# A change to a kernel

A Trainium2 kernel in raw Bass. Each change is traced through the code before it is run; then its result is given, and at the end why.

## The inputs

The reference program's inputs, by name, type and shape:

~~~text
L0_attn_x: float32 [2, 512, 512]
L0_attn_w_q: float32 [512, 512]
L0_attn_w_k: float32 [512, 512]
L0_attn_w_v: float32 [512, 512]
L0_attn_w_o: float32 [512, 512]
L0_ffn_gate_w: float32 [1376, 512]
L0_ffn_up_w: float32 [1376, 512]
L0_ffn_down_w: float32 [512, 1376]
L0_ffn_gate_scale: float32 []
L0_ffn_up_scale: float32 []
L0_ffn_down_scale: float32 []
L1_attn_in_proj_w: float32 [18560, 512]
L1_attn_conv_w: float32 [10240, 1, 4]
L1_attn_conv_b: float32 [10240]
L1_attn_dt_bias: float32 [128]
L1_attn_A_log: float32 [128]
L1_attn_D: float32 [128]
L1_attn_norm_w: float32 [8192]
L1_attn_out_w: float32 [512, 8192]
L1_ffn_lora_A: float32 [8, 16, 512]
L1_ffn_lora_B: float32 [8, 512, 16]
L1_ffn_W: float32 [512, 512]
L1_ffn_bias: float32 [512]
L1_ffn_lora_weights: float32 [8]
~~~

## The kernel

This version passes the check below. Parts that the changes do not touch are left out, as marked.

~~~python
from contextlib import ExitStack
import concourse.bass as bass
import numpy as np
from concourse import mybir
F32 = mybir.dt.float32
F32R = mybir.dt.float32r
ALU = mybir.AluOpType
ACT = mybir.ActivationFunctionType
AX = mybir.AxisListType
P = 128
B, L, D = 2, 512, 512
T = B * L
KT = D // P
# ... lines 14 to 18 left out
NB = 4
# ... lines 20 to 26 left out
H, HP, N, G = 128, 64, 128, 8
INTER = H * HP
CONV = INTER + 2 * G * N
CS = 128
NTOK = T // CS
NC = L // CS
HU = 8
CU = HU * HP // P
LN_EPS = 1e-5
# ... lines 36 to 55 left out
def after(eng, sem, value):
    if not isinstance(value, int) or value > 0:
        eng.wait_ge(sem, value)
class FeedMarks:
    def __init__(self, nc, ctx, name, raw_slots):
        self.arrived = [ctx.enter_context(nc.semaphore(f"{name}_arrived{s}")) for s in range(raw_slots)]
        self.hi_done = ctx.enter_context(nc.semaphore(f"{name}_hi_done"))
        self.lo_done = ctx.enter_context(nc.semaphore(f"{name}_lo_done"))
class Feed:
    def __init__(self, nc, ctx, name, slots, raw_slots, used, side="left", home=None, marks=None, halves=None):
        self.slots, self.raw_slots, self.used = slots, raw_slots, used
        self.begun = 0
        self.raw = home
        if home is None:
            self.raw = ctx.enter_context(nc.sbuf_tensor(f"{name}_raw", [P, raw_slots, 512], F32, side=side))
        if halves is None:
            halves = [ctx.enter_context(nc.sbuf_tensor(f"{name}_{n}", [P, slots, 512], F32R, side=side))
                      for n in ("hi", "lo")]
        self.hi, self.lo = halves
        marks = FeedMarks(nc, ctx, name, raw_slots) if marks is None else marks
        self.arrived, self.hi_done, self.lo_done = marks.arrived, marks.hi_done, marks.lo_done
    def begin(self, n, w, row):
        self.begun, self.w, self.row = n, w, row
    def begin_load(self, sp):
        for n in range(self.begun):
            self.load(sp, self.w, self.row + n, 0, n)
    def begin_hi(self, act):
        for n in range(self.begun):
            self.split_hi(act, 0, n, 0)
    def begin_lo(self, dve):
        for n in range(self.begun):
            self.split_lo(dve, 0, n)
    def load(self, sp, w, row, base, n):
        after(sp, self.lo_done, base + (n - self.raw_slots + 1))
        s = n % self.raw_slots
        sp.dma_start(self.raw[:, s, :], w[row]).then_inc(self.arrived[s], 16)
    def split_hi(self, act, base, n, rounds, scale=None):
        act.wait_ge(self.arrived[n % self.raw_slots], (rounds + 1) * 16)
        after(act, self.used, base + (n - self.slots + 1))
        src = self.raw[:, n % self.raw_slots, :]
        if scale is None:
            i = act.activation(self.hi[:, n % self.slots, :], src, ACT.Copy)
        else:
            i = act.activation(self.hi[:, n % self.slots, :], src, ACT.Copy, scale=scale)
        i.then_inc(self.hi_done, 1)
    def split_lo(self, dve, base, n, scale=None):
        dve.wait_ge(self.hi_done, base + (n + 1))
        hi = self.hi[:, n % self.slots, :].bitcast(F32)
        src = self.raw[:, n % self.raw_slots, :]
        lo = self.lo[:, n % self.slots, :]
        if scale is None:
            i = dve.tensor_tensor(lo, src, hi, ALU.subtract)
        else:
            i = dve.scalar_tensor_tensor(lo, src, scale, hi, ALU.mult, ALU.subtract)
        i.then_inc(self.lo_done, 1)
def product(pe, out, whi, wlo, xhi, xlo, start, stop):
# ... lines 112 to 203 stand in the diff
    def __init__(self, nc, ctx, h, qs, ks):
        sem = lambda n: ctx.enter_context(nc.semaphore(f"hid_{n}"))
        self.hi_done, self.lo_done = sem("hi_done"), sem("lo_done")
        self.h = h
        part = lambda x: x[:].rearrange("p n j t -> p n (j t)")
        self.hi, self.lo = part(qs), part(ks)
    def high(self, act, k):
        act.activation(self.hi[:, k % 2, :], self.h[:, k, :], ACT.Copy).then_inc(self.hi_done, 1)
    def low(self, dve, k):
        dve.wait_ge(self.hi_done, k + 1)
        dve.tensor_tensor(self.lo[:, k % 2, :], self.h[:, k, :], self.hi[:, k % 2, :].bitcast(F32), ALU.subtract
                          ).then_inc(self.lo_done, 1)
class Stacks:
    def __init__(self, nc, ctx, qs, ks):
        sem = lambda n: ctx.enter_context(nc.semaphore(f"stk_{n}"))
        sb = lambda n, s, d=F32: ctx.enter_context(nc.sbuf_tensor(f"stk_{n}", s, d))
        self.cleared, self.key_sum = sem("cleared"), sem("key_sum")
        self.row_sum, self.max_done, self.neg_done, self.neg_t = map(sem, "row_sum max_done neg_done neg_t".split())
        self.stacked = [sem(f"stacked{i}") for i in range(NB)]
        self.qs, self.ks = qs, ks
        self.vs = sb("vs", [P, 2, NC, HQ, 32])
        self.v = sb("v", [P, NTOK, D])
        self.neg_hi, self.neg_lo = sem("neg_hi"), sem("neg_lo")
        self.max_in = [sem(f"max_in{i}") for i in range(NB)]
        self.nmh = sb("nmh", [HQ * 4, 2, P], F32R)
        self.nml = sb("nml", [HQ * 4, 2, P], F32R)
        self.mx = sb("mx", [P, 2, HQ * 4])
        self.nm = sb("nm", [P, 2, HQ * 4])
# ... lines 232 to 234 left out
    def stack(self, sp, c, it, i):
        n = it * NB + i
        after(sp, self.key_sum, (n - NB + 1) * 16)
        r = it * P + i // 2 * 64
        for row, dst, side, part in ((0, self.qs, 0, 0), (1, self.qs, 0, 0), (2, self.qs, 0, 1),
                                     (0, self.ks, 1, 0), (1, self.ks, 1, 1), (2, self.ks, 1, 0)):
            for half in range(2):
                src = c.qk_rows[part, side, bass.ds(r + half * 2 * DK, 2 * DK), i % 2 * L:(i % 2 + 1) * L]
                at = half * HALF + row * DK
                sp.dma_start(dst[at:at + DK, i, :, :].bitcast(F32),
                             src.rearrange("(h d) t -> d h t", h=2)).then_inc(self.stacked[i], 16)
    def row_step(self, pe, rows, it, i, u, deep):
# ... lines 247 to 251 left out
        for half in range(2):
            at = slice(half * HALF, half * HALF + KSTACK)
            mm = pe.matmul(rows[:, u % deep, half, :], self.qs[at, i, u // 4, qt * P:(qt + 1) * P],
                           self.ks[at, i, u // 4, :], start=True, stop=True)
        mm.then_inc(self.row_sum, 1)
# ... lines 257 to 264 left out
    def turn(self, pe, c, ptr, it, i):
        n = it * NB + i
        pe.wait_ge(self.neg_done, n + 1)
        after(pe, self.neg_lo, n)
        pe.transpose(ptr[0:HQ * 4, 0:P], self.nm[:, i % 2, :], c.ident[:]).then_inc(self.neg_t, 1)
    def high(self, act, ptr, it, i):
        n = it * NB + i
        act.wait_ge(self.neg_t, n + 1)
        if not isinstance(it, int) or it > 0 or i >= 2:
            act.wait_ge(self.max_in[(i + 2) % NB], (it + (0 if i < 2 else 1)) * 4 * 16)
        act.activation(self.nmh[:, i % 2, :], ptr[0:HQ * 4, 0:P], ACT.Copy).then_inc(self.neg_hi, 1)
    def low(self, dve, ptr, it, i):
        n = it * NB + i
        dve.wait_ge(self.neg_hi, n + 1)
        if not isinstance(it, int) or it > 0 or i >= 2:
            dve.wait_ge(self.max_in[(i + 2) % NB], (it + (0 if i < 2 else 1)) * 4 * 16)
        dve.tensor_tensor(self.nml[:, i % 2, :], ptr[0:HQ * 4, 0:P], self.nmh[:, i % 2, :].bitcast(F32),
                          ALU.subtract).then_inc(self.neg_lo, 1)
    def neg_max(self, sp, it, i):
        n = it * NB + i
        sp.wait_ge(self.neg_lo, n + 1)
        for r, src in ((0, self.nmh), (1, self.nml)):
            for half in range(2):
                at = half * HALF + KSTACK + r
                sp.dma_start(self.qs[at:at + 1, i, :, :].bitcast(F32)
                             .rearrange("o j (q t) -> o (j q) t", q=4),
                             src[half * 8:half * 8 + 8, i % 2, :].bitcast(F32)).then_inc(self.max_in[i], 16)
    def negate(self, dve, it, i):
        n = it * NB + i
        dve.wait_ge(self.max_done, n * 8 + 8)
# ... lines 295 to 301 stand in the diff
        NR = 3
        parts_out = [sem(f"parts_out{i}") for i in range(NR)]
        qk_hi = ctx.enter_context(nc.sbuf_tensor("qk_hi", [P, NR, T], F32R))
# ... lines 305 to 310 stand in the diff
        v, S = st.v, feed.slots
        ptr = ps[:, 2, 0, :]
# ... lines 313 to 318 stand in the diff
        def _(sp):
            def parts(n):
                sp.wait_ge(qk_l, n + 1)
                for part, src in enumerate((qk_hi, qk_lo)):
                    sp.dma_start(c.qk_dram[part, n % 2 * KT + n // 2], src[:, n % NR, :].bitcast(F32)
                                 ).then_inc(parts_out[n % NR], 16)
                if n == 1:
# ... lines 326 to 333 stand in the diff
                if n >= S + 2:
                    parts(n - S - 2)
            for n in range(3 * KT - S - 2, nqk):
# ... lines 337 to 357 stand in the diff
                for k in range(KT):
                    if t == 0:
                        pe.wait_ge(feed.lo_done, nqk + k + 1)
                    s = (nqk + k) % S
                    mm = product(pe, pv[:, t % 2, :], xhi[:, k, t * P:(t + 1) * P],
                                 xlo[:, k, t * P:(t + 1) * P], feed.hi[:, s, :], feed.lo[:, s, :],
                                 k == 0, k == KT - 1)
                mm.then_inc(v_sum, 1)
                if t == 0:
                    pe.wait_ge(qk_l, nqk)
                for u in (2 * t, 2 * t + 1):
                    st.row_step(pe, ps, 0, u // 8, u % 8, 2)
                if t == HELD:
                    st.turn(pe, c, ptr, 0, 0)
        @block.scalar
        def _(act):
            def hi(n):
                act.wait_ge(tile_done, n + 1)
# ... lines 376 to 381 stand in the diff
                if n >= S:
                    hi(n - S)
            for t in range(NTOK):
                act.wait_ge(v_sum, t + 1)
                act.activation(v[:, t, :], pv[:, t % 2, :], ACT.Copy).then_inc(v_out, 1)
                if t == HELD:
                    st.high(act, ptr, 0, 0)
                    next_feed.begin_hi(act)
        @block.vector
        def _(dve):
            def lo(n):
                dve.wait_ge(qk_h, n + 1)
# ... lines 394 to 399 stand in the diff
                if n >= S:
                    lo(n - S)
            for i in range(2):
                for u in range(8):
                    st.maximum(dve, ps, 0, i, u, 2)
                    if (i, u) == (1, 1):
                        st.low(dve, ptr, 0, 0)
                st.negate(dve, 0, i)
def move_sums(sp, c, oe, out_moved, it, i):
    r = it * P + i // 2 * 64
    for j in range(HQ):
        for k in (1, 0):
            sp.dma_start(c.att_dram[k, bass.ds(r + j * DK, DK), i % 2 * L:(i % 2 + 1) * L],
                         oe[32 * j + DK * k:32 * j + DK * (k + 1), i % 2, :]
                         ).then_inc(out_moved[i % 2], 16)
def emit_attention(nc, c, w, xhi, xlo, st, hid, feed, tile_done, out_moved, oe):
    with ExitStack() as ctx:
        sem = lambda n: ctx.enter_context(nc.semaphore(f"att_{n}"))
        exp_done, pv_step, out_copied, v_staged = map(
            sem, "exp_done pv_step out_copied v_staged".split())
        h = hid.h
        half_done, tanh_done, evac_done, scale_set = map(sem, "half_done tanh_done evac_done scale_set".split())
        key_sum, stacked, qs, ks, vs, v = st.key_sum, st.stacked, st.qs, st.ks, st.vs, st.v
        neg_hi, neg_lo, max_in = st.neg_hi, st.neg_lo, st.max_in
        sb = lambda n, s, d=F32: ctx.enter_context(nc.sbuf_tensor(f"att_{n}", s, d))
        pt = sb("pt", [P, 2, HQ, L])
        scales = sb("scales", [P, 3])
        rows = ctx.enter_context(nc.psum_tensor("att_rows", [P, 1, 2, L], F32))
        keys = ctx.enter_context(nc.psum_tensor("att_keys", [P, 2, L], F32))
        pvs = ctx.enter_context(nc.psum_tensor("att_pv", [P, L], F32))
        ptr = ctx.enter_context(nc.psum_tensor("att_tr", [P, 512], F32))
        gu = ctx.enter_context(nc.psum_tensor("att_gu", [P, B, L], F32))
        block = ctx.enter_context(nc.Block())
# ... lines 433 to 451 left out
        def _(pool):
            def stage(it, i):
                n = it * NB + i
                after(pool, pv_step, (n - 1) * NC)
                src = v[:, i % 2 * NC:(i % 2 + 1) * NC, bass.ds(it * P + i // 2 * 64, 64)]
                pool.tensor_copy(vs[:, i % 2, :, :, 0:DK],
                                 src.rearrange("p t (h d) -> p t h d", h=HQ)).then_inc(v_staged, 1)
            def body(it, last):
                for i in range(NB):
                    stage(it, i)
                    for k in range(8):
                        for nn, half in ended(i * 8 + k, last):
                            if half == 0:
                                feed.split_lo(pool, it * (2 * PER), nn + 2)
            sweep(pool, body)
        @block.sync
        def _(sp):
# ... lines 469 to 493 left out
        def _(pe):
# ... lines 495 to 503 left out
            def pv(it, i, kt):
# ... lines 505 to 509 left out
                for j in range(HQ):
                    mm = pe.matmul(pvs[32 * j:32 * j + 32, :], vs[:, i % 2, kt, j, :],
                                   pt[:, kt % 2, j, :], start=(kt == 0), stop=(kt == NC - 1))
                mm.then_inc(pv_step, 1)
            def gate_up(it, m):
                nn, b, k, p = m // MM, m % MM // (MM // 2), m % (MM // 2) // 3, m % 3
                n = tile(it, nn)
                if k == 0 and p == 0:
                    if b == 0:
                        pe.wait_ge(feed.lo_done, n + 1)
# ... lines 520 to 522 left out
                mm = pe.matmul(gu[:, b, :], wlo if p == 0 else whi, alo if p == 1 else ahi,
                               start=(k == 0 and p == 0), stop=(k == KT - 1 and p == 2))
                if k == KT - 1 and p == 2:
                    mm.then_inc(half_done if b == 0 else tile_done, 1)
# ... lines 527 to 546 left out
        def _(dve):
            def out(it, i):
                n = it * NB + i
                dve.wait_ge(pv_step, n * NC + NC)
# ... lines 551 to 555 left out
            def inner(it, nn, b):
                n = tile(it, nn)
                dst = h[:, bass.ds(it * PER + nn // 2, 1), b * L:(b + 1) * L].rearrange("p j t -> p (j t)")
                if nn % 2 == 0:
                    dve.wait_ge(tanh_done, it * (2 * PER) + (nn + b + 1))
                    dve.scalar_tensor_tensor(dst, dst, 1.0, gu[:, b, :], ALU.add, ALU.mult).then_inc(evac_done, 1)
                else:
                    dve.wait_ge(half_done if b == 0 else tile_done, n + 1)
# ... lines 564 to 587 left out
            dve.tensor_scalar(scales[:, 0:1], sc(0), 0.5, None, ALU.mult).then_inc(scale_set, 1)
            dve.tensor_tensor(scales[:, 2:3], sc(1), sc(2), ALU.mult).then_inc(scale_set, 1)
            dve.wait_ge(scale_set, 2)
            dve.tensor_tensor(scales[:, 1:2], scales[:, 0:1], scales[:, 2:3], ALU.mult).then_inc(scale_set, 1)
# ... lines 592 to 595 left out
        def _(act):
# ... lines 597 to 628 left out
def emit_down(nc, c, w, xhi, xlo, hid, feed, tile_done, att_moved, oe, dt_feed, ssm_feed):
    with ExitStack() as ctx:
        sem = lambda n: ctx.enter_context(nc.semaphore(f"down_{n}"))
# ... lines 632 to 638 left out
        sb = lambda n, s, d=F32: ctx.enter_context(nc.sbuf_tensor(f"down_{n}", s, d))
# ... lines 640 to 644 left out
        stats = sb("stats", [P, NTOK, 6])
        mv = sb("mean_var", [P, NTOK, 2])
        rs = sb("rstd", [P, NTOK])
# ... lines 648 to 651 left out
        ps = ctx.enter_context(nc.psum_tensor("down_ps", [P, NTOK, D], F32))
        block = ctx.enter_context(nc.Block())
        FIRST = 2 * FT
        OUT = FIRST + FT
        tokens = lambda t: slice(t * CS, (t + 1) * CS)
        turned_tile = lambda t: ps[:, t, :].rearrange("p (k n) -> p k n", k=KT)
        @block.sync
        def _(sp):
# ... lines 660 to 687 left out
        def _(pe):
            for k in range(FT):
# ... lines 690 to 693 left out
                for t in range(NTOK):
                    mm = product(pe, ps[:, t, :], h_hi[:, k % 2, tokens(t)], h_lo[:, k % 2, tokens(t)],
                                 feed.hi[:, q, :], feed.lo[:, q, :], k == 0, False)
                mm.then_inc(tile_done, 1)
            def turn_norm(t):
                pe.wait_ge(scaled, t + 1)
                for k in range(KT):
                    mm = pe.transpose(turned_tile(t)[:, k, :], xn[:, t % 2, k * P:(k + 1) * P], c.ident[:])
                mm.then_inc(turned, 1)
            def turn_sum(t):
                pe.wait_ge(lo_done, t + 1)
                for k in range(KT):
                    mm = pe.transpose(turned_tile(t)[:, k, :], x1[:, t, k * P:(k + 1) * P], c.ident[:])
                mm.then_inc(x_turned, 1)
            for t in range(NTOK):
                for k in range(KT):
# ... lines 710 to 713 left out
                    mm = product(pe, ps[:, t, :], whi[:, tokens(t)], wlo[:, tokens(t)],
# ... lines 715 to 724 left out
        def _(act):
# ... lines 726 to 761 left out
        def _(dve):
# ... lines 763 to 795 left out
            def scale(t):
# ... lines 797 to 802 left out
            def low(t):
                dve.wait_ge(hi_done, t + 1)
                dve.tensor_tensor(xlo[:, :, tokens(t)], turned_tile(t), xhi[:, :, tokens(t)].bitcast(F32),
                                  ALU.subtract).then_inc(lo_done, 1)
# ... lines 807 to 813 left out
        def _(pool):
            for n in range(FIRST + 2, OUT):
                feed.split_lo(pool, 0, n)
            for k in range(KT):
                n = OUT + k
                pool.wait_ge(o_hi_done, k + 1)
                pool.tensor_tensor(o_lo[:, k, :], feed.raw[:, n % feed.raw_slots, :], o_hi[:, k, :].bitcast(F32),
                                   ALU.subtract).then_inc(feed.lo_done, 1)
            dt_feed.begin_lo(pool)
            ssm_feed.begin_lo(pool)
def emit_ssm(nc, c, w, xhi, xlo, feed, tile_done, dt_feed, dt_tile, semaphores, x_out):
    with ExitStack() as ctx:
        sem = lambda n: semaphores.enter_context(nc.semaphore(f"ssm_{n}"))
# ... lines 827 to 844 left out
        sb = lambda n, s: ctx.enter_context(nc.sbuf_tensor(f"ssm_{n}", s, F32))
# ... lines 846 to 876 left out
        pp = ctx.enter_context(nc.psum_tensor("ssm_pp", [P, 2, B, L], F32))
        p_y = ctx.enter_context(nc.psum_tensor("ssm_py", [P, 2, CU, CS], F32))
        p_state = ctx.enter_context(nc.psum_tensor("ssm_pstate", [P, CU * P], F32))
        p_turn = ctx.enter_context(nc.psum_tensor("ssm_turn", [P, CU * P], F32))
# ... lines 881 to 920 left out
        base = (bc[:, 0, :], bc[:, 1, :], xc[:, 0, 2, :], xc[:, 0, 3, :])
# ... lines 922 to 937 left out
        def slot(e):
            return pp[:, e % 2, :, :].rearrange("p b t -> p (b t)")
# ... lines 940 to 961 left out
        o.base, o.h_hi, o.h_lo = base, h_hi, h_lo
# ... lines 963 to 965 left out
        o.hi, o.lo = wide(xhi[:, 0:2, :]), wide(xhi[:, 2:4, :])
        o.g_hi, o.g_lo = xlo[:, 0:2, :], xlo[:, 2:4, :]
        o.rs = (feed.raw[:, 0:2, :].rearrange("p s n -> p (s n)"), *(xc[:, 1, k, :] for k in range(CU)),
                *(gt[:, 1, k, :] for k in range(CU - 1)))
# ... lines 970 to 992 left out
        block = ctx.enter_context(nc.Block())
# ... lines 994 to 997 left out
        def _(sp):
# ... lines 999 to 1083 left out
        def _(pe):
# ... lines 1085 to 1124 left out
            def turn(g, s):
                if s == 0:
                    pe.wait_ge(x_done, g * NCV + (CU + 2))
                if s == NTOK:
                    pe.wait_ge(x_done, g * NCV + NCV)
                after(pe, xp_done, g * NS + s)
                t = s % NTOK
                for ct in range(CU):
                    mm = pe.transpose(p_turn[:, ct * P:(ct + 1) * P],
                                      xc[:, s // NTOK, ct, t * CS:(t + 1) * CS], c.ident[:])
                mm.then_inc(turned, 1)
            def squares(unit):
                for b in range(B):
                    mm = pe.matmul(p_state[32 * b:32 * b + 32, :], c.ones[:, 0:32], sqs[:, unit, b * L:(b + 1) * L],
                                   start=True, stop=True)
                mm.then_inc(var_sum, 1)
            def scan(g, s):
# ... lines 1142 to 1163 left out
                for ct in range(CU):
# ... lines 1165 to 1170 left out
                    for r in range(2):
                        h = 2 * ct + r
                        mm = pe.matmul(p_y[r * HP:(r + 1) * HP, s % 2, ct, :], xp[:, s % 2, h * HP:(h + 1) * HP],
# ... lines 1174 to 1176 left out
            for b in range(B):
                for k in range(KT):
                    mm = product(pe, pp[:, 1, b, :], dt_feed.hi[:, 0, k * P:(k + 1) * P],
# ... lines 1180 to 1182 left out
            for e in range(FIRST):
# ... lines 1184 to 1186 left out
                if e in (DT_TURN, DT_TURN + 1):
                    pe.wait_ge(dt_dve, 5 + NTOK)
                    pe.wait_ge(dt_act, 4 + NTOK)
                    for i in range(4) if e == DT_TURN else range(4, 6):
# ... lines 1191 to 1193 left out
                        for q in range(NC):
                            t = i % 2 * NC + q
                            mm = pe.transpose(dt_bank(i)[:, q, :], src[:, t * CS:(t + 1) * CS], c.ident[:])
# ... lines 1197 to 1220 left out
        def _(act):
            def high(r):
                gg, rr = r
                feed.split_hi(act, gg * GT, rr, gg * (GT // feed.raw_slots) + rr // feed.raw_slots)
# ... lines 1225 to 1264 left out
            def lags(g, s):
# ... lines 1266 to 1270 left out
                for h in range(HU):
                    i = act.activation(sct[:, s % 2, h, :], cumb[:, s % 2, 0, h, :], ACT.Relu, scale=-1.0,
                                       bias=gpar[:, unit, 0, s % NTOK, h:h + 1])
# ... lines 1274 to 1297 left out
            for e in range(FIRST):
                if e == DT_EXP:
                    act.wait_ge(dt_dve, 5 + NTOK)
                    for t in range(NTOK):
                        act.activation(dl[:, t, :], cum[:, t, :], ACT.Exp, scale=-1.0,
                                       bias=cum[:, t, CS - 1:CS]).then_inc(dt_act, 1)
# ... lines 1304 to 1362 left out
        def _(dve):
# ... lines 1364 to 1442 left out
            for e in range(FIRST):
# ... lines 1444 to 1458 left out
                if e == DT_TURN + 1:
                    for i in range(6):
                        dve.wait_ge(dt_turned, i + 1)
                        for q in range(NC):
                            mv = dve.tensor_copy(par[:, :, i // 2, i % 2 * NC + q, :],
# ... lines 1464 to 1496 left out
        def _(pool):
# ... lines 1498 to 1537 left out
            def low(r):
                gg, rr = r
                feed.split_lo(pool, gg * GT, rr)
# ... lines 1541 to 1565 left out
class OutMarks:
    def __init__(self, nc, ctx):
        sem = lambda n: ctx.enter_context(nc.semaphore(f"out_{n}"))
        (self.tile_done, self.sq_in, self.eps_set, self.std, self.rstd, self.rstd_out, self.rstd_in, self.x_in,
         self.scaled, self.g_hi_done, self.g_lo_done, self.added, self.stored, self.sq_sum,
         self.base_added, self.rest_in, self.sums_done, self.lora_hi, self.lora_lo) = several = [sem(n) for n in (
            "tile_done sq_in eps_set std rstd rstd_out rstd_in x_in scaled g_hi_done g_lo_done added stored "
            "sq_sum base_added rest_in sums_done lora_hi lora_lo").split()]
        self.g_in = [sem(f"g_in{i}") for i in range(4)]
        self.feed = FeedMarks(nc, ctx, "out", 4)
        self.cleared = [*several, *self.g_in, *self.feed.arrived, self.feed.hi_done, self.feed.lo_done]
class OutHomes:
    pass
class Output:
    NR, NQ, NB = 4, 2, 2 * CU
    def __init__(self, nc, ctx, c, w, m, homes, x_out):
        self.c, self.w, self.m, self.o, self.x_out = c, w, m, homes, x_out
        self.feed = Feed(nc, ctx, "out", 4, 4, m.tile_done, home=homes.raw, marks=m.feed, halves=(homes.hi, homes.lo))
        sb = lambda n, s: ctx.enter_context(nc.sbuf_tensor(f"out_{n}", s, F32))
        self.sums = sb("sums", [P, T // P])
        self.halves = sb("halves", [P, 2, T // P])
        self.eps = sb("eps", [P, 1])
# ... lines 1588 to 1600 left out
    def first_rstd(self, sp):
        self.o.weights_split(sp)
        self.o.rstd_written(sp)
        sp.dma_start(self.o.rs[0], self.c.rs_dram[0].partition_broadcast(P)).then_inc(self.m.rstd_in, 16)
    def sync(self, sp, squares_out):
        c, m, o, NB = self.c, self.m, self.o, self.NB
# ... lines 1607 to 1609 left out
        for n in range(G * NB):
# ... lines 1611 to 1617 left out
            if g == 0 and j < G - 2:
                sp.dma_start(o.rs[j + 1], c.rs_dram[j + 1].partition_broadcast(P)).then_inc(m.rest_in, 16)
# ... lines 1620 to 1626 left out
            if n == NB:
                sp.wait_ge(m.rstd, 1)
                sp.dma_start(over_partitions(c.rs_dram[G - 1:G]), self.sums[:]).then_inc(m.rstd_out, 16)
            if n == 2 * NB:
                sp.wait_ge(m.rstd_out, 16)
                sp.dma_start(o.rs[G - 1], c.rs_dram[G - 1].partition_broadcast(P)).then_inc(m.rstd_in, 16)
            if n == (G - 1) * NB:
                sp.dma_start(o.x, c.x1_dram).then_inc(m.x_in, 16)
        done = 0
        for k, _, cols in o.pairs:
# ... lines 1637 to 1640 left out
    def tensor(self, pe, last_squares):
        m, o, NB, NQ, feed = self.m, self.o, self.NB, self.NQ, self.feed
# ... lines 1643 to 1653 left out
        pe.wait_ge(m.lora_lo, B)
# ... lines 1655 to 1664 left out
        for n in range(G * NB):
            pe.wait_ge(m.g_lo_done, n + 1)
            pe.wait_ge(feed.lo_done, n + 1)
            if n == 0:
# ... lines 1669 to 1672 left out
                gated(n, SQ).then_inc(m.tile_done, 1)
            elif n < G * NB - 1:
                for bank in (0, 2, 4, 6, 1, 3, 5, 7):
                    mm = gated(n, bank)
                mm.then_inc(m.tile_done, 1)
            else:
                for bank in range(8):
                    mm = gated(n, bank, True)
                    if bank in (1, 3, 5, 6, 7):
                        mm.then_inc(m.sums_done, 1)
    def high(self, act, n):
        norm_w = self.c.vec[:, V_NW + n:V_NW + n + 1]
        self.feed.split_hi(act, 0, n, n // self.feed.raw_slots, norm_w)
# ... lines 1686 to 1693 left out
    def scalar(self, act, copy_squares):
        m, NB = self.m, self.NB
        self.g_high(act, 0)
        for n in range(G * NB):
            if n > 0:
                self.high(act, n)
            if n == 4:
                act.wait_ge(m.eps_set, 1)
                act.wait_ge(m.sq_sum, 1)
                act.activation(self.sums[:], self.sums[:], ACT.Sqrt, scale=1.0 / GS, bias=self.eps[:, 0:1]
                               ).then_inc(m.std, 1)
            if n + 1 < G * NB:
                self.g_high(act, n + 1)
            if n == 0:
                copy_squares()
    def vector(self, dve):
        c, m, o, NB, NR, NQ = self.c, self.m, self.o, self.NB, self.NR, self.NQ
        def low(n):
            self.feed.split_lo(dve, 0, n, c.vec[:, V_NW + n:V_NW + n + 1])
        def scale_g(n):
            dve.wait_ge(m.g_in[n % NR], (n // NR + 1) * 16)
            after(dve, m.g_lo_done, n - NQ + 1)
            dve.tensor_tensor(o.gs[:, n % NQ, :], o.graw[n % NR], o.rs[n // NB], ALU.mult).then_inc(m.scaled, 1)
        def g_low(n):
            dve.wait_ge(m.g_hi_done, n + 1)
            dve.tensor_tensor(o.g_lo[:, n % NQ, :], o.gs[:, n % NQ, :], o.g_hi[:, n % NQ, :].bitcast(F32),
                              ALU.subtract).then_inc(m.g_lo_done, 1)
        dve.memset(self.eps[:], RMS_EPS).then_inc(m.eps_set, 1)
# ... lines 1722 to 1725 left out
        for n in range(G * NB):
# ... lines 1727 to 1730 left out
            if n == 5:
                dve.wait_ge(m.std, 1)
                dve.reciprocal(self.sums[:], self.sums[:]).then_inc(m.rstd, 1)
# ... lines 1734 to 1737 left out
            if n >= G * NB - KT:
                k = n - (G * NB - KT)
                if k == 0:
                    dve.wait_ge(m.x_in, 16)
                    o.base_copied(dve)
                dve.tensor_tensor(o.x[:, k, :], o.x[:, k, :], o.base[k], ALU.add).then_inc(m.base_added, 1)
# ... lines 1744 to 1746 left out
            if n > 0:
                low(n)
        dve.wait_ge(m.base_added, KT)
        for n, (k, bank, cols) in enumerate(o.pairs):
            dve.wait_ge(m.sums_done, n + 1)
            dve.scalar_tensor_tensor(o.x[:, k, cols], bank, c.vec[:, V_OB + k:V_OB + k + 1], o.x[:, k, cols],
                                     ALU.add, ALU.add).then_inc(m.added, 1)
class Constants:
    pass
def build(nc, w, vec, x_rows, x_out, upto=99):
    c = Constants()
    c.vec_dram, c.x_rows = vec, x_rows
    scratch = lambda n, s: nc.dram_tensor(n, s, F32).ap()
    c.qk_dram = scratch("qk_parts", (2, 2 * KT, P, T))
    c.qk_rows = c.qk_dram.rearrange("a (s n) p t -> a s (n p) t", s=2)
    c.att_dram = scratch("att_sums", (2, D, T))
    c.x1_dram = scratch("x_mid", (P, KT, T))
    c.cum_dram = scratch("dt_sums", (NTOK, 2, H, CS))
    c.g_dram = scratch("gated", (INTER // P, P, T))
    c.dec_dram = scratch("chunk_decays", (H, NTOK))
    c.par_dram = scratch("dt_by_token", (2 * G, P, 3, NTOK, HU))
    c.var_dram = scratch("squares", (2, G, T))
    c.rs_dram = scratch("rstd", (G, T))
    with ExitStack() as ctx:
        sb = lambda cx, n, s, d=F32, side="left": cx.enter_context(nc.sbuf_tensor(n, s, d, side=side))
# ... lines 1772 to 1778 stand in the diff
            ssm_done, dt_done = sem(cs, "ssm_tile_done"), sem(cs, "dt_tile_done")
            ssm_feed = Feed(nc, cs, "ssm", 3, 3, ssm_done)
            dt_feed = Feed(nc, cs, "dtw", 1, 1, dt_done, home=())
            with ExitStack() as cx:
                ffn_done = sem(cx, "ffn_tile_done")
                ffn_feed = Feed(nc, cx, "ffn", 3, 3, ffn_done)
                ffn_feed.begin(2, w, W_FFN)
                att_moved = [sem(cx, f"att_moved{i}") for i in range(2)]
                qs = sb(cx, "stk_qs", [P, NB, HQ // 2, L], F32R)
                ks = sb(cx, "stk_ks", [P, NB, HQ // 2, L], F32R)
                with ExitStack() as cy:
                    st = Stacks(nc, cy, qs, ks)
                    with ExitStack() as cz:
# ... lines 1792 to 1801 stand in the diff
                    emit_attention(nc, c, w, xhi, xlo, st, hid, ffn_feed, ffn_done, att_moved, oe)
                if upto <= 1: return
                dt_feed.raw = h[:, 6:7, 0:512]
                ssm_feed.begin(3, w, W_SSM)
                dt_feed.begin(1, w, W_DT)
                emit_down(nc, c, w, xhi, xlo, hid, ffn_feed, ffn_done, att_moved, oe, dt_feed, ssm_feed)
            if upto <= 3: return
            emit_ssm(nc, c, w, xhi, xlo, ssm_feed, ssm_done, dt_feed, dt_done, cs, x_out)
def layout(i):
    a = {k: np.ascontiguousarray(v) for k, v in i.items()}
    def cols(m):
        m = m.reshape(-1, P, KT, P)
        return m.transpose(0, 3, 2, 1).reshape(-1, P, KT * P)
    def rows(m):
        return m.reshape(-1, P, D)
    def padded(m):
# ... lines 1818 to 1822 left out
    zb, zc, zt = np.split(proj[2 * (INTER // P):], [G, 2 * G])
    parts = {"B": (zb, 1), "C": (zc, 1), "x": (zx, 2 * CU), "g": (zg, 2 * CU)}
# ... lines 1825 to 1831 left out
    w = np.concatenate([
        np.stack([cols(a["L0_attn_w_q"]), cols(a["L0_attn_w_k"])], 1).reshape(-1, P, D), rows(np.ascontiguousarray(a["L0_attn_w_v"].T)),
        np.stack([gate, up], 1).reshape(-1, P, D), down, rows(np.ascontiguousarray(a["L0_attn_w_o"].T)),
# ... lines 1835 to 1839 left out
    vec = np.concatenate([
# ... lines 1841 to 1858 left out
~~~

## The check

Each version is built for the chip and then run in the instruction-level simulator with its race detector on. The run must end, and the outputs must be finite and agree with the reference within bounds. A version can fail by a data race, a semaphore race, a deadlock, NaN or inf, wrong values, a read of memory that it has not written, or a refusal by the build. The simulator fills memory that was never written with NaN and refuses most reads of bytes that still belong to an earlier tile.

## Change 1, to the kernel above

~~~diff
--- before.py
+++ after.py
@@ -112,92 +112,94 @@
     pe.matmul(out, wlo, xhi, start=start, stop=False)
     pe.matmul(out, whi, xlo, start=False, stop=False)
     return pe.matmul(out, whi, xhi, start=False, stop=stop)
-def emit_constants(nc, ctx, c):
-    ready = ctx.enter_context(nc.semaphore("const_ready"))
-    vec_in = ctx.enter_context(nc.semaphore("vec_in"))
-    eps_ready = ctx.enter_context(nc.semaphore("eps_ready"))
-    with nc.Block() as block:
-        @block.gpsimd
-        def _(pool):
-            pool.memset(c.ident[:], 0.0).then_inc(ready, 1)
-            pool.memset(c.ones[:], 1.0).then_inc(ready, 1)
-            pool.memset(c.causal[:], 1.0).then_inc(ready, 1)
-            pool.wait_ge(ready, 3)
-            pool.affine_select(out=c.ident[:], in_=c.ident[:], compare_op=ALU.not_equal, fill=1.0,
-                               base=0, pattern=[[-1, P]], channel_multiplier=1).then_inc(ready, 1)
-            pool.affine_select(out=c.causal[:], in_=c.causal[:], compare_op=ALU.is_ge, fill=0.0,
-                               base=0, pattern=[[1, P]], channel_multiplier=-1).then_inc(ready, 1)
-            pool.wait_ge(ready, 5)
-        @block.sync
-        def _(sp):
-            sp.dma_start(c.vec[:], c.vec_dram).then_inc(vec_in, 16)
-            sp.wait_ge(vec_in, 16)
-        @block.vector
-        def _(dve):
-            dve.memset(c.eps[:], LN_EPS).then_inc(eps_ready, 1)
-def emit_first_norm(nc, c, x_load, x, xhi, xlo, feed, ps):
-    with ExitStack() as ctx:
+class FirstNorm:
+    def __init__(self, nc, ctx, c, x_load, x, xhi, xlo, slots):
         sem = lambda n: ctx.enter_context(nc.semaphore(f"ln0_{n}"))
-        stats_done, var_done, std_done, rstd_done, normed, turned, hi_done, lo_done = map(
-            sem, "stats_done var_done std_done rstd_done normed turned hi_done lo_done".split())
-        x_in = [sem(f"x_in{t}") for t in range(NTOK)]
+        (self.const_ready, self.vec_in, self.eps_ready, self.stats_done, self.var_done, self.std_done, self.rstd_done,
+         self.shift_done, self.normed, self.turned, self.hi_done, self.lo_done) = map(
+            sem, ("const_ready vec_in eps_ready stats_done var_done std_done rstd_done "
+                  "shift_done normed turned hi_done lo_done").split())
+        self.x_in = [sem(f"x_in{t}") for t in range(NTOK)]
         sb = lambda n, s: ctx.enter_context(nc.sbuf_tensor(f"ln0_{n}", s, F32))
-        stats = sb("stats", [P, NTOK, 6])
-        mv = sb("mean_var", [P, NTOK, 2])
-        rs = sb("rstd", [P, NTOK])
-        slots = 4
-        block = ctx.enter_context(nc.Block())
-        tokens = lambda t: slice(t * CS, (t + 1) * CS)
-        @block.sync
-        def _(sp):
-            for t in range(NTOK):
-                sp.dma_start(x[:, t, :], x_load[tokens(t), :]).then_inc(x_in[t], 16)
-            feed.begin_load(sp)
-        @block.tensor
-        def _(pe):
-            for t in range(NTOK):
-                pe.wait_ge(normed, t + 1)
-                after(pe, lo_done, t - slots + 1)
-                for k in range(KT):
-                    mm = pe.transpose(ps[:, t % slots, k, :], x[:, t, k * P:(k + 1) * P], c.ident[:])
-                mm.then_inc(turned, 1)
-        @block.scalar
-        def _(act):
-            for t in range(NTOK + 2):
-                if t < NTOK:
-                    act.wait_ge(var_done, t + 1)
-                    act.activation(rs[:, t:t + 1], mv[:, t, 1:2], ACT.Sqrt, bias=c.eps[:, 0:1]
-                                   ).then_inc(std_done, 1)
-                if t >= 2:
-                    act.wait_ge(turned, t - 1)
-                    act.activation(xhi[:, :, tokens(t - 2)], ps[:, (t - 2) % slots, :, :], ACT.Copy
-                                   ).then_inc(hi_done, 1)
-            feed.begin_hi(act)
-        @block.vector
-        def _(dve):
-            def moments(t):
-                dve.wait_ge(x_in[t], 16)
-                dve.bn_stats(stats[:, t, :], x[:, t, :]).then_inc(stats_done, 1)
-                dve.wait_ge(stats_done, t + 1)
-                dve.bn_aggr(mv[:, t, :], stats[:, t, :]).then_inc(var_done, 1)
-            def normalise(t):
-                dve.wait_ge(std_done, t + 1)
-                dve.reciprocal(rs[:, t:t + 1], rs[:, t:t + 1]).then_inc(rstd_done, 1)
-                dve.wait_ge(rstd_done, t + 1)
-                dve.tensor_scalar(x[:, t, :], x[:, t, :], mv[:, t, 0:1], rs[:, t:t + 1], ALU.subtract, ALU.mult
-                                  ).then_inc(normed, 1)
-            def low(t):
-                dve.wait_ge(hi_done, t + 1)
-                dve.tensor_tensor(xlo[:, :, tokens(t)], ps[:, t % slots, :, :],
-                                  xhi[:, :, tokens(t)].bitcast(F32), ALU.subtract).then_inc(lo_done, 1)
-            for t in range(NTOK + 2):
-                if t < NTOK:
-                    moments(t)
-                if 1 <= t <= NTOK:
-                    normalise(t - 1)
-                if t >= 2:
-                    low(t - 2)
-            feed.begin_lo(dve)
+        self.stats = sb("stats", [P, NTOK, 6])
+        self.mv = sb("mean_var", [P, NTOK, 2])
+        self.rs = sb("rstd", [P, NTOK])
+        self.shift = sb("shift", [P, NTOK])
+        self.c, self.x_load, self.x, self.xhi, self.xlo, self.slots = c, x_load, x, xhi, xlo, slots
+    def tokens(self, t):
+        return slice(t * CS, (t + 1) * CS)
+    def slot(self, t):
+        return self.slots[t % len(self.slots)].rearrange("p (k n) -> p k n", k=KT)
+    def constants(self, pool):
+        c, ready = self.c, self.const_ready
+        pool.memset(c.ident[:], 0.0).then_inc(ready, 1)
+        pool.memset(c.ones[:], 1.0).then_inc(ready, 1)
+        pool.memset(c.causal[:], 1.0).then_inc(ready, 1)
+        pool.wait_ge(ready, 3)
+        pool.affine_select(out=c.ident[:], in_=c.ident[:], compare_op=ALU.not_equal, fill=1.0,
+                           base=0, pattern=[[-1, P]], channel_multiplier=1).then_inc(ready, 1)
+        pool.affine_select(out=c.causal[:], in_=c.causal[:], compare_op=ALU.is_ge, fill=0.0,
+                           base=0, pattern=[[1, P]], channel_multiplier=-1).then_inc(ready, 1)
+    def load(self, sp):
+        for t in range(NTOK):
+            sp.dma_start(self.x[:, t, :], self.x_load[self.tokens(t), :]).then_inc(self.x_in[t], 16)
+    def load_vectors(self, sp):
+        sp.dma_start(self.c.vec[:], self.c.vec_dram).then_inc(self.vec_in, 16)
+    def turn(self, pe, t):
+        if t == 0:
+            pe.wait_ge(self.const_ready, 5)
+        pe.wait_ge(self.normed, t + 1)
+        after(pe, self.lo_done, t - len(self.slots) + 1)
+        for k in range(KT):
+            mm = pe.transpose(self.slot(t)[:, k, :], self.x[:, t, k * P:(k + 1) * P], self.c.ident[:])
+        mm.then_inc(self.turned, 1)
+    def root(self, act, t):
+        if t == 0:
+            act.wait_ge(self.eps_ready, 1)
+        act.wait_ge(self.var_done, t + 1)
+        act.activation(self.rs[:, t:t + 1], self.mv[:, t, 1:2], ACT.Sqrt, bias=self.c.eps[:, 0:1]
+                       ).then_inc(self.std_done, 1)
+    def normalise(self, act, t):
+        act.wait_ge(self.shift_done, t + 1)
+        act.activation(self.x[:, t, :], self.x[:, t, :], ACT.Identity, scale=self.rs[:, t:t + 1],
+                       bias=self.shift[:, t:t + 1]).then_inc(self.normed, 1)
+    def high(self, act, t):
+        act.wait_ge(self.turned, t + 1)
+        act.activation(self.xhi[:, :, self.tokens(t)], self.slot(t), ACT.Copy).then_inc(self.hi_done, 1)
+    def scalar(self, act, feed):
+        for t in range(NTOK + 2):
+            if t < NTOK:
+                self.root(act, t)
+            if 1 <= t <= NTOK:
+                self.normalise(act, t - 1)
+            if t >= 2:
+                self.high(act, t - 2)
+            if 4 <= t < 4 + feed.begun:
+                feed.split_hi(act, 0, t - 4, 0)
+    def moments(self, dve, t):
+        dve.wait_ge(self.x_in[t], 16)
+        dve.bn_stats(self.stats[:, t, :], self.x[:, t, :]).then_inc(self.stats_done, 1)
+        dve.wait_ge(self.stats_done, t + 1)
+        dve.bn_aggr(self.mv[:, t, :], self.stats[:, t, :]).then_inc(self.var_done, 1)
+    def scalars(self, dve, t):
+        dve.wait_ge(self.std_done, t + 1)
+        dve.reciprocal(self.rs[:, t:t + 1], self.rs[:, t:t + 1]).then_inc(self.rstd_done, 1)
+        dve.wait_ge(self.rstd_done, t + 1)
+        dve.scalar_tensor_tensor(self.shift[:, t:t + 1], self.mv[:, t, 0:1], -1.0, self.rs[:, t:t + 1],
+                                 ALU.mult, ALU.mult).then_inc(self.shift_done, 1)
+    def low(self, dve, t):
+        dve.wait_ge(self.hi_done, t + 1)
+        dve.tensor_tensor(self.xlo[:, :, self.tokens(t)], self.slot(t),
+                          self.xhi[:, :, self.tokens(t)].bitcast(F32), ALU.subtract).then_inc(self.lo_done, 1)
+    def vector(self, dve):
+        dve.memset(self.c.eps[:], LN_EPS).then_inc(self.eps_ready, 1)
+        for t in range(NTOK + 2):
+            if t < NTOK:
+                self.moments(dve, t)
+            if 1 <= t <= NTOK:
+                self.scalars(dve, t - 1)
+            if t >= 2:
+                self.low(dve, t - 2)
 def over_partitions(rows):
     return rows.rearrange("g t -> (g t)").rearrange("(p k) -> p k", p=P)
 class Hidden:
@@ -295,7 +297,7 @@
         after(dve, self.neg_t, n - 1)
         dve.tensor_scalar(self.nm[:, i % 2, :], self.mx[:, i % 2, :], -1.0, None, ALU.mult
                           ).then_inc(self.neg_done, 1)
-def emit_qkv(nc, c, w, xhi, xlo, st, feed, tile_done, next_feed):
+def emit_qkv(nc, c, w, x_load, xhi, xlo, st, feed, tile_done, next_feed):
     with ExitStack() as ctx:
         sem = lambda n: ctx.enter_context(nc.semaphore(f"qkv_{n}"))
         qk_h, qk_l, v_sum, v_out = map(sem, "qk_h qk_l v_sum v_out".split())
@@ -305,6 +307,7 @@
         qk_lo = ctx.enter_context(nc.sbuf_tensor("qk_lo", [P, NR, T], F32R))
         ps = ctx.enter_context(nc.psum_tensor("qkv_ps", [P, 3, B, L], F32))
         pv = ctx.enter_context(nc.psum_tensor("qkv_pv", [P, 2, 512], F32))
+        norm = FirstNorm(nc, ctx, c, x_load, st.v, xhi, xlo, (pv[:, 0, :], pv[:, 1, :], ps[:, 2, 0, :], ps[:, 2, 1, :]))
         block = ctx.enter_context(nc.Block())
         nqk = 2 * KT
         scale = [DK ** -0.5, 1.0] * KT
@@ -313,6 +316,8 @@
         HELD = NTOK // 2
         @block.gpsimd
         def _(pool):
+            norm.constants(pool)
+            feed.begin_lo(pool)
             st.clear(pool)
             next_feed.begin_lo(pool)
         @block.sync
@@ -326,8 +331,11 @@
                     for s in parts_out[0:2]:
                         sp.wait_ge(s, 32)
                     sp.wait_ge(st.cleared, 2)
-                    for i in range(NB - 1):
-                        st.stack(sp, c, 0, i)
+                if 1 <= n < NB:
+                    st.stack(sp, c, 0, n - 1)
+            norm.load(sp)
+            feed.begin_load(sp)
+            norm.load_vectors(sp)
             for n in range(3 * KT):
                 if n >= feed.begun:
                     feed.load(sp, w, W_QKV + n, 0, n)
@@ -337,21 +345,37 @@
                 parts(n)
             next_feed.begin_load(sp)
             st.neg_max(sp, 0, 0)
+            sp.wait_ge(norm.vec_in, 16)
             for i, s in enumerate(parts_out):
                 sp.wait_ge(s, len(range(i, nqk, NR)) * 32)
         @block.tensor
         def _(pe):
-            for n in range(nqk):
+            def half(n, b):
                 s = n % S
-                pe.wait_ge(feed.lo_done, n + 1)
-                if n >= 3:
-                    pe.wait_ge(qk_l, n - 2)
+                if b == 0:
+                    pe.wait_ge(feed.lo_done, n + 1)
+                    if n >= 3:
+                        pe.wait_ge(qk_l, n - 2)
+                for k in range(KT):
+                    mm = product(pe, ps[:, n % 3, b, :], feed.hi[:, s, k * P:(k + 1) * P],
+                                 feed.lo[:, s, k * P:(k + 1) * P], xhi[:, k, b * L:(b + 1) * L],
+                                 xlo[:, k, b * L:(b + 1) * L], k == 0, k == KT - 1)
+                if b == B - 1:
+                    mm.then_inc(tile_done, 1)
+            for t in range(NC + 1):
+                norm.turn(pe, t)
+            pe.wait_ge(norm.lo_done, NC)
+            half(0, 0)
+            norm.turn(pe, NC + 1)
+            norm.turn(pe, NC + 2)
+            half(1, 0)
+            norm.turn(pe, NC + 3)
+            pe.wait_ge(norm.lo_done, NTOK)
+            half(0, 1)
+            half(1, 1)
+            for n in range(2, nqk):
                 for b in range(B):
-                    for k in range(KT):
-                        mm = product(pe, ps[:, n % 3, b, :], feed.hi[:, s, k * P:(k + 1) * P],
-                                     feed.lo[:, s, k * P:(k + 1) * P], xhi[:, k, b * L:(b + 1) * L],
-                                     xlo[:, k, b * L:(b + 1) * L], k == 0, k == KT - 1)
-                mm.then_inc(tile_done, 1)
+                    half(n, b)
             for t in range(NTOK):
                 if t >= 2:
                     pe.wait_ge(v_out, t - 1)
@@ -376,6 +400,7 @@
                 after(act, parts_out[n % NR], n // NR * 32)
                 act.activation(qk_hi[:, n % NR, :], ps[:, n % 3, :, :].rearrange("p b t -> p (b t)"),
                                ACT.Copy, scale=scale[n]).then_inc(qk_h, 1)
+            norm.scalar(act, feed)
             for n in range(3 * KT):
                 if n >= feed.begun:
                     feed.split_hi(act, 0, n, n // feed.raw_slots)
@@ -394,6 +419,7 @@
                 dve.scalar_tensor_tensor(qk_lo[:, n % NR, :], ps[:, n % 3, :, :].rearrange("p b t -> p (b t)"),
                                          scale[n], qk_hi[:, n % NR, :].bitcast(F32),
                                          ALU.mult, ALU.subtract).then_inc(qk_l, 1)
+            norm.vector(dve)
             for n in range(3 * KT):
                 if n >= feed.begun:
                     feed.split_lo(dve, 0, n)
@@ -1772,7 +1798,6 @@
         c.ident, c.ones = sb(ctx, "ident", [P, P]), sb(ctx, "ones", [P, P])
         c.causal = sb(ctx, "causal", [P, P])
         c.eps, c.vec = sb(ctx, "eps", [P, 1]), sb(ctx, "vectors", [P, NV])
-        emit_constants(nc, ctx, c)
         xhi, xlo = sb(ctx, "xhi", [P, KT, T], F32R), sb(ctx, "xlo", [P, KT, T], F32R)
         sem = lambda cx, n: cx.enter_context(nc.semaphore(n))
         with ExitStack() as cs:
@@ -1792,10 +1817,7 @@
                         qkv_done = sem(cz, "qkv_tile_done")
                         qkv_feed = Feed(nc, cz, "qkv", 4, 4, qkv_done)
                         qkv_feed.begin(3, w, W_QKV)
-                        with ExitStack() as ca:
-                            ps = ca.enter_context(nc.psum_tensor("ln0_ps", [P, 4, KT, CS], F32))
-                            emit_first_norm(nc, c, x_rows, st.v, xhi, xlo, qkv_feed, ps)
-                        emit_qkv(nc, c, w, xhi, xlo, st, qkv_feed, qkv_done, ffn_feed)
+                        emit_qkv(nc, c, w, x_rows, xhi, xlo, st, qkv_feed, qkv_done, ffn_feed)
                     h = sb(cx, "ffn_h", [P, FT, T], F32, "right")
                     hid = Hidden(nc, cx, h, qs, ks)
                     oe = ssm_feed.raw[:, 0:2, :]
~~~

### Trace

1. The hunks, in order.
- `FirstNorm` replaces `emit_constants` and `emit_first_norm`. Its semaphores are `ln0_*`; its tiles are `stats`, `mv`, `rs` and the new `shift`. Normalising moves from DVE to ACT.
- `emit_qkv` gains `x_load` and builds `norm` over four PSUM slots: `pv[:,0]`, `pv[:,1]`, `ps[:,2,0]`, `ps[:,2,1]`.
- Pool gains `norm.constants(pool)` and `feed.begin_lo(pool)`.
- SP issues one `st.stack` at each of n=1..3, gains the three load calls, and waits for `vec_in` at its end.
- PE interleaves `norm.turn` with `half(n, b)`.
- ACT and DVE gain `norm.scalar(act, feed)` and `norm.vector(dve)`.
- `build` drops the two separate blocks.

2. Constants. The removed blocks took their closing barriers away. Outside Pool, `c.ident` is first read in `turn(pe, 0)`, behind `pe.wait_ge(self.const_ready, 5)`. Three memsets and two selects, all from Pool, give exactly 5. `c.eps` is read in `root(0)`, behind `eps_ready` 1. SP waits for `vec_in` 16 inside this block. These reads have their waits.

3. New operands. `shift[:, t:t+1]` is [P,1], written by `scalar_tensor_tensor` as mean * -1 * rstd. ACT `Identity` with scale `rs` and bias `shift` gives (x - mean) * rstd. The Trainium skill (ScalarE: Activation LUTs) states func(scale*in+bias) with [128,1] pointer operands. The operands are SBUF F32 and the algebra agrees with the old subtract and multiply. `shift_done` t+1 follows `rstd_done` t+1, so ACT reads both scalars after DVE's writes. `x[:, t]` was read by `bn_stats` before `stats_done`, so the in-place write comes after it.

4. PSUM. `ps` is 3*2=6 banks and `pv` is 2, which makes 8. Turn 4 reuses `pv[:,0]` after `lo_done` 1, and turn 7 reuses `ps[:,2,1]` after `lo_done` 4. Does a product meet a slot still in use? `half(0, ·)` and `half(1, ·)` use ps[0] and ps[1]; ps[2] is first used by `half(2,0)`, after `pe.wait_ge(norm.lo_done, NTOK)`, value 8. The pv banks are used later still. ACT `high` and DVE `low` on one bank are separated by `hi_done`.

5. Does the interleaving deadlock?
- PE does turns 0..4. Turn 4 needs `normed` 5, from ACT at t=5; ACT's `high(3)` there needs only `turned` 4.
- PE then waits for `norm.lo_done` 4, from DVE at t=5 through `low(3)`. `half(0,0)` needs `feed.lo_done` 1: ACT splits tile 0 at t=4 and Pool follows.
- ACT t=6 gives `normed` 6, and its `high(4)` needs turn 4, already issued. ACT t=7 gives `normed` 7 before `high(5)` waits for `turned` 6. Turn 6 then gives `turned` 7.
- `half(1,0)` needs `feed.lo_done` 2; tile 1 was split high at t=5. ACT t=8 gives `normed` 8 before `high(6)`. Turn 7 gives 8, t=9 does `high(7)`, and `lo_done` reaches 8.
- DVE at each t needs `std_done` t and `hi_done` t-1, both given by ACT earlier or in the same trip.
No cycle appears.

6. xhi/xlo halves. `half(0,0)` reads tokens 0..511 after four `low`s, while ACT and DVE write tokens 512 up. The b=1 halves wait for 8. `tile_done` is incremented by `half(0,1)`, then `half(1,1)`, on one engine in order.

7. SP stacking. Values i=0..2 all have i//2*64 of 0 or 64, inside row tile 0, and at n=1 both parts of q and k tile 0 are waited for at 32. `parts(2)` and `parts(3)` are issued after that wait, and ACT's `hi(3)` waits for `parts_out[0]` 32. The three stacks come after the one wait for `st.cleared` on the same queue. Nothing is lost here.

8. Now the feed's counter. Previously DVE did `feed.begin_lo(dve)` and then n=3..11 in `emit_qkv`, so every increment of `feed.lo_done` came from one engine. Now `feed.begin_lo(pool)` gives the increments for n=0,1,2, and DVE's `feed.split_lo(dve, 0, n)` gives those from n=3. Is DVE's first increment ordered after Pool's third?
- DVE's `split_lo(3)` waits for `feed.hi_done` 4, an ACT count. ACT's `split_hi(3)` waits for `arrived[3]` 16, and `after(act, self.used, 3 - 4 + 1)` is value 0, so no wait is emitted.
- SP's `load(3)` has `after(..., 0)`, again none.
- DVE enters this loop after `low(7)`, hence after `turned` 8. PE issued turn 7 after `half(1,0)`, which waited for `feed.lo_done` 2. So Pool's tiles 0 and 1 are ordered before DVE's increment.
- Pool's tile 2 waits for `hi_done` 3 and has no reader in that chain. ACT gave `hi_done` 3 at t=6 and went on without asking about Pool.
Nothing orders Pool's third increment against DVE's first.

9. Which wait can confuse them? `half(2,0)` does `pe.wait_ge(feed.lo_done, 3)`. The count may be 2 from Pool plus 1 from DVE's tile 3, and PE would then read `feed.lo[:, 2, :]` while Pool writes it. `qk_l` does not help, as its wait begins at n>=3. SP's `load(6)` waits for the same value 3 before overwriting raw slot 2, which Pool reads in `split_lo(2)`. Pool would normally be long done, but the architecture page of the Trainium skill says engines run in parallel and synchronise only through semaphores, so likely timing gives no order.

10. Does a later DVE wait close it? DVE's next trip is `split_lo(4)` and then `lo(0)`, waiting for `qk_h`; both come after the increment in question. Pool's `st.clear` follows `begin_lo`, and `st.cleared` is waited for by SP only at `parts(1)`, in loop trip n=7, after `load(6)`. The other feeds' visible switches stay on Pool: ffn begins and continues there in attention and down.

11. Space. `ln0` tiles add 192+64+32+32 = 320 bytes of payload beside the qkv buffers, a small growth.

12. Weighing. Norm handoffs, PSUM reuse and progress close. The open place is `feed.lo_done` with two unordered incrementers around value 3, present in the dependency graph on every schedule. The forecast is a semaphore race on that wait; the data race on `feed.lo[:, 2, :]` or raw slot 2 is its consequence and ranks second.

Verdict before the run: it fails with a semaphore race (chance of passing: 14 in 100).

### Result

The version failed with a semaphore race.

~~~text
SemaphoreRace: DVE (I-798) increments semaphore 140:qkv_lo_done from 3 to 4 and is not ordered after SP (I-92)'s wait for it >= 3, which can be met by Pool (I-65) (incremented it to 3) and also by this update: on hardware the wait may pass after either.
~~~

## Trying a fix

Steps 8 to 10 found this. SP (I-92) is `load(6)`'s wait for 3; Pool (I-65) is the third `begin_lo` increment; DVE (I-798) is `split_lo(3)`. DVE needs an order after Pool's third increment; one wait before its loop supplies it and leaves the early splits on Pool.

~~~diff
--- before.py
+++ after.py
@@ -421,4 +421,5 @@
                                          ALU.mult, ALU.subtract).then_inc(qk_l, 1)
             norm.vector(dve)
+            dve.wait_ge(feed.lo_done, feed.begun)
             for n in range(3 * KT):
                 if n >= feed.begun:
~~~

`feed.begun` is 3, so every DVE increment follows all three of Pool's, and the waits for 1, 2 and 3 by SP and PE count only Pool's increments. The new wait could deadlock, but Pool's tile 2 needs only `hi_done` 3, which ACT gives at t=6 before anything that needs DVE's loop. No other printed feed changes its low-splitting engine unordered. The remaining risk is a second fault in the new norm or the interleaved stacking, hidden so far. Chance of passing: 88 in 100.

The patched version passed the check.

The pass confirms that DVE's increments now follow Pool's third, on the checker's schedule (not run on a chip). The check found no second fault behind the first. The patch cures the fault: one wait supplies the missing order, and the early splits stay on Pool. DVE may no longer start tile 3 while Pool is still splitting tile 2. The printed lines show no other place to mend.

## Why change 1 failed

The rule: an increment that a wait for at least a count did not count is safe if it is ordered after that wait, or after the increments that the wait counted. Before the change, `feed.begin_lo(dve)` kept every increment on DVE, so program order supplied this.

A chip could be harmed: if Pool ran late, SP could overwrite raw slot 2 while Pool still reads it.

The trace in hindsight. The forecast was right, by the right cause. Step 8 decided it by following DVE's chain back to `lo_done` 2 and finding no link to Pool's third increment. Step 9 named both waits for 3: SP's in `load(6)`, which the message reports, and PE's in `half(2,0)`, which it does not name. The data race that step 12 ranked second has the same root, and the patched version leaves no room for it. The pass settles for the checker the points closed in steps 2 to 7: constants, new operands, PSUM slots, progress, token halves and stacking. In step 10 the remark on other feeds covered visible lines only.

To carry over. When a change lets a second engine increment the same counting semaphore, check for each wait on it that every increment the wait did not count is ordered after that wait, or after all the increments that the wait counted, not merely after most of them.
